# A change to a kernel

A Trainium2 kernel in raw Bass. Each change is traced through the code before it is run; then its result is given, and at the end why.

## The inputs

From the reference program:

~~~python
kernel_name = 'mk_lm_tower_d1_tok_ids768_r4_3c4454'
~~~

The reference program's inputs, by name, type and shape:

~~~text
x: int32 [2, 2048]
L0_tok_color_W: float32 [4, 64]
L0_tok_shape_W: float32 [4, 64]
L0_tok_quantity_W: float32 [4, 64]
L0_tok_special_W: float32 [6, 192]
L0_attn_norm1_w: float32 [192]
L0_attn_in_proj_w: float32 [192, 920]
L0_attn_conv_w: float32 [512, 4]
L0_attn_conv_b: float32 [512]
L0_attn_dt_bias: float32 [24]
L0_attn_A_log: float32 [24]
L0_attn_D: float32 [24]
L0_attn_out_proj_w: float32 [384, 192]
L0_attn_norm2_w: float32 [192]
L0_attn_w_gate: float32 [192, 768]
L0_attn_w_up: float32 [192, 768]
L0_attn_w_down: float32 [768, 192]
L0_ffn_gate_weight: float32 [8, 192]
L0_ffn_gate_bias: float32 [8]
L0_ffn_w1: float32 [8, 128, 192]
L0_ffn_w2: float32 [8, 192, 128]
L0_ffn_w3: float32 [8, 128, 192]
L0_ffn_sw1: float32 [128, 192]
L0_ffn_sw2: float32 [192, 128]
L0_ffn_sw3: float32 [128, 192]
~~~

## The kernel

This version passes the check below. Parts that the changes do not touch are left out, as marked.

~~~python
from contextlib import ExitStack
import concourse.bass as bass
from concourse import mybir
ALU = mybir.AluOpType
ACT = mybir.ActivationFunctionType
AX_X = mybir.AxisListType.X
F32 = mybir.dt.float32
F16 = mybir.dt.float16
BF16 = mybir.dt.bfloat16
I32 = mybir.dt.int32
NB = 2
L = 2048
Q = 128
NC = L // Q
D = 192
DH, DT = 128, D - 128
V = 70
DI = 384
NH, HD = 24, 16
NS = 64
KC = 4
NM = (DI + 2 * NS) // 128
# ... lines 23 to 26 left out
HG = 4
DT_AT = 64
NQ = NH // HG
KT = DI // 128
ZD = DI + NH
# ... lines 32 to 39 left out
assert sorted(h for unit in UNITS for h in unit) == list(range(NH)) and len(UNITS) == NQ
# ... lines 41 to 51 left out
def later(c):
    return not (isinstance(c, int) and c == 0)
# ... lines 54 to 63 left out
def program(nc, tokens, position, vocab_ids, table, weights, norms, conv_w, conv_b, shared_rows, d_skip, w_out, w_down,
            w2, identity, lower_ones, head_rows, pair_rows, spread_rows, out):
    with ExitStack() as ctx:
# ... lines 67 to 92 left out
        wo = sb("wo", [128, DI // 128, D])
# ... lines 94 to 143 left out
        xw = sb("xw", [128, NB, DI])
# ... lines 145 to 148 left out
        state = sb("state", [128, NB, DI])
# ... lines 150 to 195 left out
        bank = [ctx.enter_context(nc.psum_tensor(f"bank{i}", [128, 512], F32)) for i in range(8)]
        p_pair = bank[0:2]
        p_out = bank[2:4]
        p_misc, p_d0, p_d1, p_y = bank[4:8]
        p_d = (p_d0, p_d1)
        in_first, in_small, in_w, in_late = sem("in_first"), sem("in_small"), sem("in_w"), sem("in_late")
# ... lines 202 to 209 left out
        pre_v, front_v, back_v, pre_p, front_p, back_p, back_a = (sem(n) for n in (
            "pre_v", "front_v", "back_v", "pre_p", "front_p", "back_p", "back_a"))
# ... lines 212 to 215 left out
        dx_ready, dn_ready, de_ready, dl_ready, pab_ready = (sem(n) for n in (
            "dx_ready", "dn_ready", "de_ready", "dl_ready", "pab_ready"))
# ... lines 218 to 224 left out
        xt_done = [sem(f"xt_done{b}") for b in range(NB)]
        lj_high, lj_ready = sem("lj_high"), sem("lj_ready")
        xd_ready = [sem(f"xd_ready{b}") for b in range(NB)]
        xk_ready = sem("xk_ready")
        ri_in, sums_out = sem("ri_in"), sem("sums_out")
        NR = NB * NQ
        d_done = sem("d_done")
        e_ready = sem("e_ready")
        m_ready = sem("m_ready")
        yq_done = sem("yq_done")
        xw_ready = [sem(f"xw_ready{b}") for b in range(NB)]
        yi_done = [sem(f"yi_done{b}") for b in range(NB)]
        t1_ready = [sem(f"t1_ready{b}") for b in range(NB)]
        t1_sum = [sem(f"t1_sum{b}") for b in range(NB)]
        sn_done = [sem(f"sn_done{b}") for b in range(NB)]
        s_decayed = [sem(f"s_decayed{b}") for b in range(NB)]
        s_ready = [sem(f"s_ready{b}") for b in range(NB)]
        y_sum = [sem(f"y_sum{b}") for b in range(NB)]
        y_ready = [sem(f"y_ready{b}") for b in range(NB)]
        m_out, hm_ready, rm_ready, vn_ready, vt_done = (sem(n) for n in (
            "m_out", "hm_ready", "rm_ready", "vn_ready", "vt_done"))
        v_hi_ready, v_hi_tail, v_lo_ready, v_lo_tail = (sem(n) for n in (
            "v_hi_ready", "v_hi_tail", "v_lo_ready", "v_lo_tail"))
        gu_done, sg_ready, gt_ready = sem("gu_done"), sem("sg_ready"), sem("gt_ready")
        mlp_done, h1_ready, stat2_ready, r2_ready, xn_ready, xnt_done = (sem(n) for n in (
            "mlp_done", "h1_ready", "stat2_ready", "r2_ready", "xn_ready", "xnt_done"))
        x_hi_ready, x_hi_tail, x_lo_ready, x_lo_tail = (sem(n) for n in (
# ... lines 252 to 258 stand in the diff
        decay_p, xs_first, out_sum = sem("decay_p"), sem("xs_first"), sem("out_sum")
        tap_ready = [sem(f"tap_ready{i}") for i in range(2)]
        zs_ready = [sem(f"zs_ready{i}") for i in range(2)]
        out_written = sem("out_written")
        def settle(eng):
            eng.sem_inc(passed, 1)
        block = ctx.enter_context(nc.Block())
        def run(eng, body):
            body(0, None, None)
            body(1, 0, None)
            body(2, 1, 0)
            with eng.Fori(1, NC - 2) as i:
                body(i + 2, i + 1, i)
            body(None, NC - 1, NC - 2)
            body(None, None, NC - 1)
        @block.sync
        def _(sp):
            def load_weights():
                part = slice(0, COL_G)
                sp.dma_start(w_raw[:, part], weights[0:DH, part]).then_inc(in_w, 16)
                sp.dma_start(wt_raw[0:DT, part], weights[DH:D, part]).then_inc(in_w, 16)
                sp.dma_start(wt_raw[DT:128, part], weights[DH:D, part]).then_inc(in_w, 16)
                sp.dma_start(nrm[:], norms).then_inc(in_w, 16)
            def load_small():
                small = [(cw_[:], conv_w), (cb_[:], conv_b), (shared[:], shared_rows.partition_broadcast(128)),
                         (dsk[:], d_skip), (spread, spread_rows.rearrange("r k f c -> r k (f c)")),
                         (hrows[:], head_rows), (pairs_of[64:128], pair_rows), (upper[:], lower_ones)]
                assert len(small) == N_SMALL
                for dst, src in small:
                    sp.dma_start(dst, src).then_inc(in_small, 16)
            def load(c):
                if later(c):
                    sp.wait_ge(onehot_ready, c)
                settle(sp)
                sp.dma_start(tok[:], tokens[:, bass.ds(c * Q, Q)].partition_broadcast(V)).then_inc(tokens_in, 16)
                if later(c):
                    sp.wait_ge(h0_ready, c)
                settle(sp)
                sp.dma_start(pos[:], position[bass.ds(c * Q, Q), :]).then_inc(position_in, 16)
            def sums_in_rows(c):
                if not later(c):
                    sp.wait_ge(setup_v, SETUP_V)
                sp.wait_ge(lj_ready, c + 1)
                settle(sp)
                sp.dma_start(sums.rearrange("b f r i -> r b f i"), lj[0:64]).then_inc(sums_out, 16)
                sp.wait_ge(sums_out, c * 16 + 16)
                settle(sp)
                if later(c):
                    sp.wait_ge(d_done, c * NR)
                settle(sp)
                for b in range(NB):
                    for f in range(2):
# ... lines 311 to 317 stand in the diff
                if later_chunk(p):
                    load(p)
                if p is not None:
                    sums_in_rows(p)
                if b is not None:
                    store(b)
            def later_chunk(p):
                return p is not None and later(p)
            sp.dma_start(ids[:], vocab_ids).then_inc(in_first, 16)
            sp.dma_start(tab[:], table).then_inc(in_first, 16)
            load(0)
            sp.dma_start(idf[:], identity).then_inc(in_first, 16)
            load_weights()
            load_small()
            rest = slice(COL_G, COLS)
            sp.dma_start(w_raw[:, rest], weights[0:DH, rest]).then_inc(in_late, 16)
            sp.dma_start(wt_raw[0:DT, rest], weights[DH:D, rest]).then_inc(in_late, 16)
            sp.dma_start(wt_raw[DT:128, rest], weights[DH:D, rest]).then_inc(in_late, 16)
            sp.dma_start(wo[:], w_out).then_inc(in_late, 16)
            sp.dma_start(wd[:], w_down).then_inc(in_late, 16)
            sp.dma_start(w2t[:], w2).then_inc(in_late, 16)
            run(sp, body)
            sp.wait_ge(out_written, 16 * NC)
        @block.gpsimd
        def _(pool):
            pool.memset(mhalf[:], -0.5).then_inc(setup_p, 1)
            pool.memset(state[:], 0.0).then_inc(setup_p, 1)
            pool.memset(xr[:, :, :, 0:KC - 1], 0.0).then_inc(setup_p, 1)
# ... lines 346 to 389 left out
            def gate(c, b):
# ... lines 391 to 393 left out
                pool.tensor_tensor(y[:, b], y[:, b], zs[:, :, b, :], ALU.mult).then_inc(y_ready[b], 1)
            def mixed(c):
                pool.wait_ge(back_a, c * 2 + 2)
                settle(pool)
                pool.tensor_scalar(vv[:], ss[:], 1.0 / D, 1e-6, ALU.mult, ALU.add).then_inc(back_p, 1)
                pool.wait_ge(back_p, c + 1)
                pool.tensor_tensor(rm[:], vv[:], mhalf[:], ALU.pow).then_inc(rm_ready, 1)
# ... lines 401 to 430 left out
            def experts(c, p):
                for e in range(NP):
                    pool.wait_ge(weighed, c * NP + e + 1)
# ... lines 434 to 439 left out
                    else:
                        pool.wait_ge(acc_done, c * NP + e)
# ... lines 442 to 447 left out
            def body(p, f, b):
                if f is not None:
                    weighted_x(f, 0)
                if b is not None:
                    mixed(b)
# ... lines 453 to 474 left out
        def _(act):
# ... lines 476 to 480 left out
            def setup_rest():
                act.wait_ge(in_late, 96)
# ... lines 483 to 510 left out
            def gates(c, i):
                t = (slice(0, 2), slice(2, KT))[i]
                act.wait_ge(z_done[i], c + 1)
                if later(c):
                    act.wait_ge(y_ready[1], c)
# ... lines 516 to 554 left out
            def operands(c):
                act.wait_ge(cum_done, c + 1)
                if later(c):
                    act.wait_ge(d_done, c * NR)
                    act.wait_ge(sums_out, c * 16)
                for f in range(2):
                    ins = act.copy(lj[0:32, :, f, :], p_misc[32 * f:32 * (f + 1), 0:NB * Q].rearrange("p (b i) -> p b i", b=NB))
                ins.then_inc(lj_high, 1)
            def decays(c):
                act.wait_ge(lj_ready, c + 1)
                if later(c):
                    act.wait_ge(s_decayed[1], c)
                    act.wait_ge(xw_ready[1], c)
                act.activation(ends[:], p_misc[:, 256:256 + 2 * NB * NH].rearrange("p (k b h) -> p k b h", k=2, b=NB),
                               ACT.Exp, scale=-1.0).then_inc(eend_ready, 1)
                for i, t in ((0, slice(0, 2)), (1, slice(2, KT))):
                    act.wait_ge(cumx_done[i], c + 1)
                    if later(c):
                        act.wait_ge(t1_ready[1], c)
                    act.activation(ecx[:, t], p_d[i][:, 0:(t.stop - t.start) * NB * Q]
                                   .rearrange("p (k b t) -> p k b t", b=NB, t=Q), ACT.Exp, scale=-1.0)\
                        .then_inc(ecx_ready[i], 1)
            def scan(c, b, between):
                for q in range(NQ):
                    if q in between:
                        between[q]()
                    r = b * NQ + q
                    act.wait_ge(d_done, c * NR + r + 1)
                    if later(c) or r - NER + 1 > 0:
# ... lines 584 to 595 stand in the diff
            def mixed_norm(c):
                act.wait_ge(rm_ready, c + 1)
                if later(c):
                    act.wait_ge(vt_done, c)
                for b in range(NB):
                    ins = act.activation(vn[:, b, :], p_out[0][:, b * D:(b + 1) * D], ACT.Copy, scale=rm[:, b:b + 1])
                ins.then_inc(vn_ready, 1)
            def swiglu(c, p):
                for f in range(NF):
                    act.wait_ge(gu_done, c * NF + f + 1)
                    if f >= 2:
                        act.wait_ge(gt_ready, c * NF + f - 1)
                    else:
                        if later(c):
                            act.wait_ge(hh_ready, c * NX)
                    act.activation(sg[:, f % 2, :], p_pair[f % 2][:, 0:NB * Q], ACT.Silu).then_inc(sg_ready, 1)
                    if f == 4 and p is not None:
                        pre_split(p)
            def route(c):
                act.wait_ge(router_done, c + 1)
                if later(c):
                    act.wait_ge(cw_ready, c)
                act.activation(th[:], p_out[0][:, 0:NB * NE].rearrange("p (b e) -> p b e", b=NB), ACT.Tanh, scale=0.5)\
                    .then_inc(th_ready, 1)
            def pre_split(c):
                split(c, ut_done, p_misc, u_h, (z_done[0], 1), u_hi_ready, u_hi_tail)
            def weigh(c, e):
                act.wait_ge(ex_done, c * NX + e + 1)
                if e >= NWT:
                    act.wait_ge(acc_done, c * NP + e - NWT + 1)
                elif later(c):
                    act.wait_ge(acc_done, c * NP)
                p = p_out[(e + 1) % 2]
                if e == 0:
                    act.copy(wt_out[:, 0], p[:, 0:NB * D].rearrange("p (b d) -> p b d", b=NB)).then_inc(weighed, 1)
                    return
                if e == 1:
                    act.wait_ge(cw_ready, c + 1)
                for b in range(NB):
                    ins = act.activation(wt_out[:, e % NWT, b], p[:, b * D:(b + 1) * D], ACT.Copy,
                                         scale=cw[:, b, e - 1:e])
                ins.then_inc(weighed, 1)
            def experts(c, p):
                for e in range(NX):
                    act.wait_ge(h13_done, c * NX + e + 1)
                    if e >= 2:
                        act.wait_ge(hh_ready, c * NX + e - 1)
                    else:
                        act.wait_ge(gt_ready, c * NF + NF - 1 + e)
# ... lines 645 to 651 stand in the diff
                            gates(p, 1)
                            gates(p, 0)
                        if e == 2:
                            convolved_first(p)
                        if e == 3:
                            operands(p)
                        if e == 5:
                            convolved_rest(p)
                        if e == 7:
                            b_on_tokens(p)
                        if e == 8:
                            decays(p)
            def split_v(b):
                split(b, vt_done, p_out[1], v_h, (gu_done, NF), v_hi_ready, v_hi_tail)
            def split_x(b):
# ... lines 667 to 675 stand in the diff
                    act.activation(warm[:], mhalf[:, 0:1], ACT.Silu)
                if f is not None:
                    skipped_x(f)
                if b is not None:
                    swiglu(b, p)
                elif p is not None:
                    if f is not None:
                        setup_rest()
                    pre_split(p)
                if f is not None:
                    scan(f, 1, {})
                if b is not None:
                    if p is not None:
                        softplus(p)
                    split_x(b)
                if p is not None:
                    convolved_in(p)
                if b is not None:
                    experts(b, p)
                elif p is not None:
                    gates(p, 1)
                    gates(p, 0)
                    convolved_first(p)
                    softplus(p)
                    operands(p)
                    convolved_rest(p)
                    b_on_tokens(p)
# ... lines 703 to 705 left out
        def _(ve):
# ... lines 707 to 746 left out
            def setup_rest(part):
                ve.wait_ge(in_late, 96)
# ... lines 749 to 814 left out
            def steps_dt(c):
# ... lines 816 to 818 left out
                ve.tensor_tensor(dx[:], p_out[0][:, DT_AT:DT_AT + NB * NH].rearrange("p (b h) -> p b h", b=NB),
                                 dtb.unsqueeze(1).to_broadcast([128, NB, NH]), ALU.add).then_inc(dx_ready, 1)
                ve.wait_ge(dx_ready, c + 1)
# ... lines 822 to 827 left out
            def operands(c):
                ve.wait_ge(lj_high, c + 1)
                if later(c):
                    ve.wait_ge(d_done, c * NR)
# ... lines 832 to 836 left out
            def scaled_x(c, b):
                ve.wait_ge(xt_done[b], c + 1)
                ve.wait_ge(pab_ready, c + 1)
                if later(c):
                    ve.wait_ge(xw_ready[b], c)
                    ve.wait_ge(yq_done, c * NR)
                blocks = xd[:, b].rearrange("p (g o) (s d) -> p g (o s) d", o=2, s=2)[:, :, 0:4:3, :]
                ve.tensor_tensor(blocks, p_d[b][:, 0:DI].rearrange("p (g o d) -> p g o d", o=2, d=HD),
                                 dt_[:, b, :].rearrange("p (g o) -> p g o", o=2).unsqueeze(3)
                                 .to_broadcast([128, NH // 2, 2, HD]), ALU.mult).then_inc(xd_ready[b], 1)
            def scan(c, b, between):
                for q in range(NQ):
                    r = b * NQ + q
                    ve.wait_ge(e_ready, c * NR + r + 1)
                    if q == 0:
                        ve.wait_ge(gm_ready, c + 1)
                    if later(c) or r - NER + 1 > 0:
                        ve.wait_ge(yq_done, c * NR + r - NER + 1)
                    ve.scalar_tensor_tensor(mr[:, r % NER], er[:, r % NER], 1.0,
                                            gm[:, b, :].unsqueeze(1).to_broadcast([128, HG, Q]), ALU.min, ALU.mult)\
                        .then_inc(m_ready, 1)
                    if q in between:
                        between[q]()
                    if q == (2, 5)[b]:
                        ve.wait_ge(yi_done[b], c + 1)
                        ve.wait_ge(ecx_ready[0], c + 1)
                        ve.wait_ge(ecx_ready[1], c + 1)
                        if later(c):
                            ve.wait_ge(y_sum[b], c)
                        ve.tensor_tensor(t1[:, b], p_misc[:, 0:DI].rearrange("p (k i) -> p k i", k=KT), ecx[:, :, b, :],
                                         ALU.mult).then_inc(t1_ready[b], 1)
            def scanned(c, b):
# ... lines 869 to 875 stand in the diff
                ve.wait_ge(sn_done[b], c + 1)
                ve.wait_ge(s_decayed[b], c + 1)
                ve.tensor_tensor(state[NS:128, b, :], state[NS:128, b, :], p_misc[NS:128, 0:DI], ALU.add).then_inc(s_ready[b], 1)
            def mixed(c):
                ve.wait_ge(vn_ready, c + 1)
                ve.wait_ge(h0_copied, c + 1)
                if later(c):
                    ve.wait_ge(h1_ready, c)
                ve.tensor_tensor(hm[:], p_out[0][:, 0:NB * D].rearrange("p (b d) -> p b d", b=NB), h0[:], ALU.add)\
                    .then_inc(hm_ready, 1)
            def swiglu(c, p):
                for t in range(NF):
                    ve.wait_ge(sg_ready, c * NF + t + 1)
                    if t == 0:
                        if later(c):
                            ve.wait_ge(mlp_done, c)
                    ve.tensor_tensor(gt[:, t, :], sg[:, t % 2, :], p_pair[t % 2][:, NB * Q:2 * NB * Q], ALU.mult)\
                        .then_inc(gt_ready, 1)
                    if p is not None:
                        if t == 1:
                            pre_norm(p)
                        if t == 2:
                            pre_apply(p)
                        if t == 4:
                            pre_split(p)
            def second_input(c):
                back_steps.start()
                ve.wait_ge(mlp_done, c + 1)
                if later(c):
                    ve.wait_ge(acc_done, c * NP)
                ve.tensor_tensor(h1[:], p_out[0][:, 0:NB * D].rearrange("p (b d) -> p b d", b=NB), hm[:], ALU.add)\
# ... lines 907 to 961 left out
                ve.wait_ge(back_v, back_steps.next(c))
                ve.tensor_scalar(g_on[:], g_rank[:].unsqueeze(3).to_broadcast([128, NB, NG, GE]), 1.5, None,
                                 ALU.is_lt).then_inc(back_v, 1)
                back_steps.next(c)
            def route_experts(c, p):
                ranks(c, sv[:], NE, before8, e_gt, e_ge, None, None)
            def route_weights(c):
                on = g_on[:].rearrange("p b g j -> p b (g j)")
                ve.tensor_tensor(e_gt[:], e_gt[:], on.unsqueeze(2).to_broadcast([128, NB, NE, NE]), ALU.mult).then_inc(back_v, 1)
                ve.tensor_tensor(g_sc[:], on, sc[:], ALU.mult).then_inc(back_v, 1)
                back_steps.next(c)
                back_steps.next(c)
                ve.wait_ge(back_v, back_steps.reached(c))
                ve.reduce_sum(e_rank[:], e_gt[:], AX_X).then_inc(back_v, 1)
                ve.wait_ge(back_v, back_steps.next(c))
                ve.scalar_tensor_tensor(e_w[:], e_rank[:], 1.5, g_sc[:], ALU.is_lt, ALU.mult).then_inc(back_v, 1)
                back_steps.next(c)
                ve.wait_ge(back_v, back_steps.reached(c))
                ve.reduce_sum(e_sum[:], e_w[:], AX_X).then_inc(back_v, 1)
                ve.wait_ge(back_v, back_steps.next(c))
                ve.tensor_scalar(e_sum1[:], e_sum[:], 1e-6, None, ALU.add).then_inc(back_v, 1)
                back_steps.next(c)
                ve.wait_ge(back_v, back_steps.reached(c))
                ve.reciprocal(e_inv[:], e_sum1[:]).then_inc(back_v, 1)
                ve.wait_ge(back_v, back_steps.next(c))
                ve.tensor_tensor(cw[:], e_w[:], e_inv[:].unsqueeze(2).to_broadcast([128, NB, NE]), ALU.mult)\
                    .then_inc(cw_ready, 1)
# ... lines 989 to 994 stand in the diff
                    else:
                        if later(c):
                            ve.wait_ge(ex_done, c * NX)
                    ve.tensor_tensor(hh[:, e % NHH, :], sg[:, e % 2, :], p_pair[e % 2][:, NB * Q:2 * NB * Q], ALU.mult)\
                        .then_inc(hh_ready, 1)
                    if e == 0:
                        route_scores(c)
                        route_groups(c, p)
                    if e == 1:
                        route_experts(c, p)
                    if e == 2:
                        route_weights(c)
                    if p is not None:
                        if e == 3:
                            for k in range(1, KC):
                                convolve_tap(p, NM - 1, k)
                        if e == 4:
                            operands(p)
                        if e == 6:
                            scaled_x(p, 0)
# ... lines 1015 to 1028 stand in the diff
                ins.then_inc(out_sum, 1)
            def split_v(b):
                split(b, v_hi_ready, v_hi_tail, p_out[1], v_h, v_l, v_lo_ready, v_lo_tail)
            def split_x(b):
                split(b, x_hi_ready, x_hi_tail, p_out[1], x_h, x_l, x_lo_ready, x_lo_tail)
            def body(p, f, b):
                def mixed_and_tokens():
                    if p is not None:
                        pre_onehot(p)
                    mixed(b)
                if f is not None:
                    scan(f, 0, {} if b is None else {3: mixed_and_tokens})
                elif b is not None:
                    mixed(b)
                if b is not None:
                    split_v(b)
                else:
                    pre_onehot(p)
                if f is not None:
                    new_state(f, 0)
                    scanned(f, 0)
                if b is not None:
                    swiglu(b, p)
                else:
                    pre_norm(p)
                    pre_apply(p)
                    if not later(p):
                        setup_first()
                    pre_split(p)
                if f is not None:
                    scan(f, 1, {} if b is None else {1: lambda: norm2(b), 3: lambda: norm2_apply(b),
# ... lines 1060 to 1099 left out
        def _(pe):
            def split_products(out_, cols, hi, lo, toks, weights_first):
                parts = ((w_hi[:, cols], hi[:, 0, toks]), (wt_hi[:, cols], hi[:, 1, toks]), (w_hi[:, cols], lo[:, toks]),
                         (w_lo[:, cols], hi[:, 0, toks]), (wt_lo[:, cols], hi[:, 1, toks]))
                for i, (w, x) in enumerate(parts):
                    a, b = (w, x) if weights_first else (x, w)
                    ins = pe.matmul(out_, a, b, start=(i == 0), stop=(i == len(parts) - 1))
# ... lines 1107 to 1128 left out
            def project_dt(c, b):
# ... lines 1130 to 1136 left out
                if later(c):
                    pe.wait_ge(dx_ready, c)
# ... lines 1139 to 1141 left out
                for i in range(NB):
                    ins = split_products(p_out[0][:, DT_AT + i * NH:DT_AT + (i + 1) * NH], slice(DI, ZD), u_h, u_l,
                                         slice(i * Q, (i + 1) * Q), False)
                ins.then_inc(dt_done, 1)
            def project_in_x(c):
# ... lines 1147 to 1150 left out
                if later(c):
                    pe.wait_ge(e_ready, c * NR)
# ... lines 1153 to 1211 left out
                for k, halves in enumerate(((0,), (0, 1), (1,))):
                    for f in halves:
                        ins = pe.matmul(p_d[k // 2][:, k % 2 * NB * Q:(k % 2 + 1) * NB * Q], spread16[:, k, f, :],
                                        lj[:, :, f, :], start=(f == halves[0]), stop=(f == halves[-1]))
                    if k >= 1:
                        ins.then_inc(cumx_done[k - 1], 1)
            def exponents(c, r):
                b, q = divmod(r, NQ)
                f = q // (NQ // 2)
                if r == 0 and not later(c):
                    pe.wait_ge(setup_v, SETUP_V)
                if r == 0:
                    pe.wait_ge(ri_in, c * 64 + 64)
                if r < 2:
                    pe.wait_ge(ecx_ready[r], c + 1)
                else:
                    pe.wait_ge(e_ready, c * NR + r - 1)
                heads, step = unit_heads(q)
                of = slice(heads[0] - f * HF, heads[-1] - f * HF + 1, step)
                pe.matmul(p_d[r % 2][:].rearrange("p (h i) -> p h i", h=HG), lj[:, b, f, :], ri[:, b, f, of, :],
                          start=True, stop=True).then_inc(d_done, 1)
            def scan(c, b, between, p=None):
                if b == 0:
                    pe.wait_ge(eend_ready, c + 1)
                    pe.wait_ge(gm_ready, c + 1)
                    pe.wait_ge(bt_ready, c + 1)
                else:
# ... lines 1239 to 1245 stand in the diff
                        pe.wait_ge(m_ready, c * NR + r + 1)
                        heads, _ = unit_heads(q)
                        for h in UNITS[q]:
                            row = h * HD % 128 // 32 * 32
                            k = h * HD // 128
                            ins = pe.matmul(p_y[row:row + 32, k * Q:(k + 1) * Q], xd[:, b, h, :],
                                            mr[:, r % NER, heads.index(h), :], start=(h % 2 == 0), stop=(h % 2 == 1))
                        ins.then_inc(yq_done, 1)
                    if first == 0:
                        state_read(c, b, p)
                    if first + 1 in between:
                        between[first + 1]()
            def state_read(c, b, p):
                if p is not None:
                    pe.wait_ge(u_lo_ready, p + 1)
                    pe.wait_ge(u_lo_tail, p + 1)
                if b == 1:
                    pe.wait_ge(s_ready[0], c + 1)
                if later(c):
                    pe.wait_ge(s_ready[b], c)
                settle(pe)
                for k in range(KT):
                    ins = pe.matmul(p_misc[:, k * Q:(k + 1) * Q], state[:, b, k * 128:(k + 1) * 128], xs[:, KT, b, :],
                                    start=True, stop=True)
                ins.then_inc(yi_done[b], 1)
            def state_share(c, b):
                pe.wait_ge(xw_ready[b], c + 1)
# ... lines 1273 to 1295 stand in the diff
                    pe.wait_ge(w_rest_hi, 4)
                    pe.wait_ge(w_rest_lo, 4)
                pe.wait_ge(v_hi_ready, c + 1)
                pe.wait_ge(v_hi_tail, c + 1)
                pe.wait_ge(v_lo_ready, c + 1)
                pe.wait_ge(v_lo_tail, c + 1)
                pe.wait_ge(hm_ready, c + 1)
                def down(f):
                    pe.wait_ge(gt_ready, c * NF + f + 1)
                    for b in range(NB):
                        ins = pe.matmul(p_out[0][:, b * D:(b + 1) * D], gt[:, f, b * Q:(b + 1) * Q], wd[:, f, :],
                                        start=(f == 0 and b == 0), stop=(f == NF - 1), skip_group_check=True)
                    if f == NF - 1:
                        ins.then_inc(mlp_done, 1)
                for f in range(NF):
                    if f >= 2:
                        pe.wait_ge(gt_ready, c * NF + f - 1)
                    else:
                        if later(c):
                            pe.wait_ge(hh_ready, c * NX)
                    o = p_pair[f % 2]
                    split_products(o[:, 0:NB * Q], slice(COL_G + f * 128, COL_G + (f + 1) * 128), v_h, v_l,
                                   slice(0, NB * Q), True)
                    split_products(o[:, NB * Q:2 * NB * Q], slice(COL_U + f * 128, COL_U + (f + 1) * 128), v_h, v_l,
                                   slice(0, NB * Q), True).then_inc(gu_done, 1)
                    if f == 0 and p is not None:
                        pre_embed(p)
                    if f == 4 and p is not None:
                        pre_turn(p)
                    if f >= 2:
                        down(f - 2)
                down(NF - 2)
                down(NF - 1)
            def turn_x(c):
                pe.wait_ge(xn_ready, c + 1)
                transpose_channels(p_out[1], xn, xnt_done)
            def experts(c, p):
                pe.wait_ge(x_hi_ready, c + 1)
                pe.wait_ge(x_hi_tail, c + 1)
                pe.wait_ge(x_lo_ready, c + 1)
                pe.wait_ge(x_lo_tail, c + 1)
                pe.wait_ge(h1_ready, c + 1)
                settle(pe)
                if p is not None:
                    pe.wait_ge(dx_ready, p + 1)
                for b in range(NB):
                    ins = split_products(p_out[0][:, b * NE:(b + 1) * NE], slice(COL_R, COLS), x_h, x_l,
                                         slice(b * Q, (b + 1) * Q), False)
                ins.then_inc(router_done, 1)
                def down(e):
                    pe.wait_ge(hh_ready, c * NX + e + 1)
# ... lines 1347 to 1353 stand in the diff
                    ins.then_inc(ex_done, 1)
                for e in range(NX):
                    if e >= 2:
                        pe.wait_ge(hh_ready, c * NX + e - 1)
                    else:
                        pe.wait_ge(gt_ready, c * NF + NF - 1 + e)
                    o, col = p_pair[e % 2], COL_E + e * 2 * NI
                    split_products(o[:, 0:NB * Q], slice(col, col + NI), x_h, x_l, slice(0, NB * Q), True)
                    split_products(o[:, NB * Q:2 * NB * Q], slice(col + NI, col + 2 * NI), x_h, x_l,
                                   slice(0, NB * Q), True).then_inc(h13_done, 1)
                    if e >= 2:
                        down(e - 2)
                    if p is not None:
                        if e == 0:
                            project_in_z(p)
                        if e == 2:
                            running_sums(p)
                        if e == 6:
                            scan_operands(p)
                        if e == 7:
                            sums_on_channels(p)
# ... lines 1375 to 1385 stand in the diff
                    turn_v(b)
                if f is not None:
                    state_share(f, 0)
                if b is not None:
                    swiglu(b, p)
                else:
                    pre_embed(p)
                    pre_turn(p)
                def tokens_steps_and_turn():
                    if p is not None:
                        project_dt(p, b)
                    turn_x(b)
                if f is not None:
                    scan(f, 1, {} if b is None else {3: tokens_steps_and_turn}, p)
                elif b is not None:
                    turn_x(b)
                if p is not None:
                    if b is None:
                        project_dt(p, None)
                    project_in_x(p)
                if f is not None:
                    state_share(f, 1)
                if b is not None:
                    experts(b, p)
                elif p is not None:
                    project_in_z(p)
                    running_sums(p)
# ... lines 1413 to 1419 left out
def kernel(x, L0_tok_color_W, L0_tok_shape_W, L0_tok_quantity_W, L0_tok_special_W, L0_attn_norm1_w,
# ... lines 1421 to 1435 left out
    for channel in range(DI):
# ... lines 1437 to 1447 left out
    z, xbc, dt = np.split(np.asarray(L0_attn_in_proj_w), [DI, 2 * DI + 2 * NS], axis=1)
# ... lines 1449 to 1453 left out
    arrays = {
# ... lines 1455 to 1462 left out
        "w_out": np.transpose(np.reshape(L0_attn_out_proj_w, (DI // 128, 128, D)), (1, 0, 2)),
# ... lines 1464 to 1477 left out
~~~

## The check

Each version is built for the chip and then run in the instruction-level simulator with its race detector on. The run must end, and the outputs must be finite and agree with the reference within bounds. A version can fail by a data race, a semaphore race, a deadlock, NaN or inf, wrong values, a read of memory that it has not written, or a refusal by the build. The simulator fills memory that was never written with NaN and refuses most reads of bytes that still belong to an earlier tile.

## Change 1, to the kernel above

~~~diff
--- before.py
+++ after.py
@@ -252,7 +252,8 @@
             "x_hi_ready", "x_hi_tail", "x_lo_ready", "x_lo_tail"))
         router_done, th_ready, cw_ready = sem("router_done"), sem("th_ready"), sem("cw_ready")
         NX = NE + 1
-        NP = NX - 2
+        NP = NX - 4
+        ND = NX - NP
         h13_done, sx_ready, hh_ready, ex_done, acc_done = (sem(n) for n in (
             "h13_done", "sx_ready", "hh_ready", "ex_done", "acc_done"))
         weighed, dt_done = sem("weighed"), sem("dt_done")
@@ -311,7 +312,7 @@
                         sp.dma_start(ri[HF:HF + 4, b, f, :, :],
                                      sums[b, f].rearrange("(g r) i -> g r i", g=4)[:, 0:HF, :]).then_inc(ri_in, 16)
             def store(c):
-                sp.wait_ge(out_sum, c * 2 + 2)
+                sp.wait_ge(out_sum, c * ND + ND)
                 settle(sp)
                 sp.dma_start(out[:, bass.ds(c * Q, Q), :].rearrange("b t d -> t b d"), acc[:]).then_inc(out_written, 16)
             def body(p, f, b):
@@ -584,12 +585,10 @@
                         act.wait_ge(m_ready, c * NR + r - NER + 1)
                     act.activation(er[:, r % NER], p_d[r % 2][:].rearrange("p (h i) -> p h i", h=HG), ACT.Exp)\
                         .then_inc(e_ready, 1)
-            def mixed(c):
-                act.wait_ge(m_out, c + 1)
-                if later(c):
-                    act.wait_ge(rm_ready, c)
-                for b in range(NB):
+            def mixed(c, b):
+                    act.wait_ge(m_out, c * NB + b + 1)
                     if later(c):
+                        act.wait_ge(rm_ready, c)
                         act.wait_ge(back_a, c * 2)
                     act.activation(junk[:, b, :], p_out[0][:, b * D:(b + 1) * D], ACT.Square, accum_out=ss[:, b:b + 1])\
                         .then_inc(back_a, 1)
@@ -645,7 +644,7 @@
                     act.activation(sg[:, e % 2, :], p_pair[e % 2][:, 0:NB * Q], ACT.Silu).then_inc(sx_ready, 1)
                     if e == 0:
                         route(c)
-                    for out_ in {2: (0,), 8: (5, 6)}.get(e, (e - 3,) if e > 3 else ()):
+                    for out_ in {2: (0,), 8: ()}.get(e, (e - 3,) if e > 3 else ()):
                         weigh(c, out_)
                     if p is not None:
                         if e == 1:
@@ -667,9 +666,10 @@
                 split(b, xnt_done, p_out[1], x_h, (h13_done, NX), x_hi_ready, x_hi_tail)
             def body(p, f, b):
                 if f is not None:
-                    scan(f, 0, {} if b is None else {2: lambda: mixed(b), 4: lambda: mixed_norm(b)})
+                    scan(f, 0, {} if b is None else {2: lambda: mixed(b, 0), 3: lambda: mixed(b, 1), 4: lambda: mixed_norm(b)})
                 elif b is not None:
-                    mixed(b)
+                    mixed(b, 0)
+                    mixed(b, 1)
                     mixed_norm(b)
                 if b is not None:
                     split_v(b)
@@ -869,7 +869,7 @@
                 ve.wait_ge(t1_sum[b], c + 1)
                 ve.wait_ge(yq_done, c * NR + (b + 1) * NQ)
                 if later(c):
-                    ve.wait_ge(m_out, c)
+                    ve.wait_ge(m_out, c * NB)
                 ve.tensor_tensor(y[:, b], p_y[:, 0:DI].rearrange("p (k i) -> p k i", k=KT), t1[:, b], ALU.add)\
                     .then_inc(y_sum[b], 1)
             def new_state(c, b):
@@ -989,6 +989,8 @@
                 assert back_steps.n == BACK_V, back_steps.n
             def experts(c, p):
                 for e in range(NX):
+                    if e == NX - 1:
+                        weighed_sum(c, NP)
                     ve.wait_ge(sx_ready, c * NX + e + 1)
                     if e >= NHH:
                         ve.wait_ge(ex_done, c * NX + e - NHH + 1)
@@ -1015,14 +1017,14 @@
                             scaled_x(p, 1)
                         if e == 7:
                             masked_g(p)
-                for e in range(NP, NX):
+                for e in range(NP + 1, NX):
                     weighed_sum(c, e)
             def weighed_sum(c, e):
                 ve.wait_ge(ex_done, c * NX + e + 1)
                 if e == NP:
                     ve.wait_ge(acc_done, c * NP + NP)
                 else:
-                    ve.wait_ge(out_sum, c * 2 + e - NP)
+                    ve.wait_ge(out_sum, c * ND + e - NP)
                 for b in range(NB):
                     ins = ve.scalar_tensor_tensor(acc[:, b], p_out[(e + 1) % 2][:, b * D:(b + 1) * D], cw[:, b, e - 1:e],
                                                   acc[:, b], ALU.mult, ALU.add)
@@ -1239,7 +1241,7 @@
                     pe.wait_ge(y_sum[0], c + 1)
                 for first in range(0, NQ, 2):
                     for q in (first, first + 1):
-                        if b * NQ + q + 2 < NR:
+                        if 3 < b * NQ + q + 2 < NR:
                             exponents(c, b * NQ + q + 2)
                     for q in (first, first + 1):
                         r = b * NQ + q
@@ -1273,23 +1275,22 @@
                 pe.wait_ge(t1_ready[b], c + 1)
                 settle(pe)
                 pe.matmul(p_misc[:, 0:DI], bt[:, b, :], xw[:, b, :], start=True, stop=True).then_inc(sn_done[b], 1)
-            def project_out(c):
-                if not later(c):
-                    pe.wait_ge(in_late, 96)
-                    pe.wait_ge(dx_ready, 2)
-                pe.wait_ge(y_ready[0], c + 1)
-                pe.wait_ge(y_ready[1], c + 1)
-                if later(c):
-                    pe.wait_ge(out_sum, c * 2 - 1)
-                for b in range(NB):
-                    for k in range(DI // 128):
-                        ins = pe.matmul(p_out[0][:, b * D:(b + 1) * D], y[:, b, k, :], wo[:, k, :],
-                                        start=(k == 0), stop=(k == DI // 128 - 1))
+            def project_out(c, b):
+                if b == 0:
+                    if not later(c):
+                        pe.wait_ge(in_late, 96)
+                        pe.wait_ge(dx_ready, 2)
+                    if later(c):
+                        pe.wait_ge(out_sum, c * ND - 1)
+                pe.wait_ge(y_ready[b], c + 1)
+                for k in range(DI // 128):
+                    ins = pe.matmul(p_out[0][:, b * D:(b + 1) * D], y[:, b, k, :], wo[:, k, :],
+                                    start=(k == 0), stop=(k == DI // 128 - 1))
                 ins.then_inc(m_out, 1)
             def turn_v(c):
                 pe.wait_ge(vn_ready, c + 1)
                 if later(c):
-                    pe.wait_ge(out_sum, c * 2)
+                    pe.wait_ge(out_sum, c * ND)
                 transpose_channels(p_out[1], vn, vt_done)
             def swiglu(c, p):
                 if not later(c):
@@ -1347,7 +1348,10 @@
                     if e == 1:
                         pe.wait_ge(th_ready, c + 1)
                     if e >= 2:
-                        pe.wait_ge(weighed, c * NP + e - 1)
+                        if e - 2 < NP:
+                            pe.wait_ge(weighed, c * NP + e - 1)
+                        else:
+                            pe.wait_ge(out_sum, c * ND + e - 1 - NP)
                     for b in range(NB):
                         ins = pe.matmul(p_out[(e + 1) % 2][:, b * D:(b + 1) * D], hh[:, e % NHH, b * Q:(b + 1) * Q],
                                         w2t[:, e, :], start=True, stop=True)
@@ -1375,11 +1379,17 @@
                 down(NX - 2)
                 down(NX - 1)
             def body(p, f, b):
-                if b is not None:
-                    project_out(b)
                 if f is not None:
                     exponents(f, 0)
                     exponents(f, 1)
+                if b is not None:
+                    project_out(b, 0)
+                if f is not None:
+                    exponents(f, 2)
+                if b is not None:
+                    project_out(b, 1)
+                if f is not None:
+                    exponents(f, 3)
                 if f is not None:
                     scan(f, 0, {} if b is None else {3: lambda: turn_v(b)})
                 elif b is not None:
~~~

### Trace

1. The hunks in order.
   - NP goes from NX-2 to NX-4, and ND = NX-NP is new. `store` waits `out_sum` at c*ND+ND.
   - ACT `mixed` takes b and waits `m_out` at c*NB+b+1. It reads `p_out[0]` columns b*D:(b+1)*D into `junk` and `ss`.
   - ACT drops weigh(5) and weigh(6). ACT body calls mixed(b,0) at q=2 and mixed(b,1) at q=3.
   - VE `scanned` waits `m_out` at c*NB. VE calls weighed_sum(c,NP) before the last hh, and the rest after the loop. The `out_sum` arithmetic uses ND.
   - PE `scan` skips exponents 2 and 3. `project_out` takes b, with `m_out` incremented once per b. `turn_v` waits on another `out_sum` value, and expert `down` waits on `out_sum` instead of `weighed` for its last two experts. PE body interleaves exponents 0 to 3 with the two projections.

2. Expert numbers. `{..., 8: ...}` and `down(NX - 1)`, with `e == 8` as the last trip, give NX=9, so NP=5 and ND=4. ACT weighs 0 at e=2, 1 at e=4, 2 at e=5, 3 at e=6, 4 at e=7 and nothing at e=8. That is five `weighed` increments per chunk. Pool runs range(5) and waits c*5+e+1, up to c*5+5. The counts agree. Pool's inner lines are partly left out.

3. Is each expert bank free before `down` rewrites it? The bank is `p_out[(e+1)%2]`.
   - down(6) takes bank index 1 and waits `weighed` at c*5+5, which is weigh(4), the last reader of index 1.
   - down(7) takes index 0 and waits `out_sum` at c*4+1, which is weighed_sum(5), the reader of index 0.
   - down(8) waits c*4+2, which is weighed_sum(6), index 1.
   
   Each wait names the reader of its own bank, so this closes.

4. Can VE's early weighed_sum(c,5) stall the ring? It needs `ex_done` c*9+6, from down(5) in PE trip 7. That needs hh of 5 and `weighed` c*5+4, from ACT trip 6. It also needs `acc_done` c*5+5, which needs weigh(4) in ACT trip 7, behind down(4) in PE trip 6. None of these needs hh of 8. PE trip 8 needs `hh_ready` c*9+7, the hh of 6, already issued by VE. On the printed lines no cycle forms.

5. The accumulation on `acc`. weighed_sum(5) waits all five `acc_done`. Then 6, 7 and 8 wait `out_sum` at c*4+1, +2 and +3, each the preceding sum. Those are completion waits, which the Trainium skill's Vector engine page asks for on a same-engine read after write. `store` waits c*4+4. The order of `acc` holds.

6. Across chunks: `project_out` waits `out_sum` at c*4-1, the sum of expert 7, the last reader of `p_out[0]`. `turn_v` waits c*4, the sum of expert 8 on `p_out[1]`. Chunk 1 gives 3 and 4. Both values fit.

7. Exponents. PE now issues r=0, 1, 2, 3 before `scan(f,0)`. In that scan q=0 and q=1 give 2 and 3, which `3 < ...` rejects, and q=2 gives 4. With b=1 the values start at NQ+2=8, and 12 is rejected as before. Each r is issued once. exponents(2) waits `e_ready` c*12+1, so `p_d[0]` has been read. exponents(3) waits c*12+2 for `p_d[1]`. The set and order of r are right.

8. Does the interleaving deadlock? ACT produces e for r=0 and 1, then waits `m_out` c*2+1. PE issues projection 0 before exponents(2), so that is met. ACT then does r=2. At q=3 it waits `m_out` c*2+2, from projection 1, which needs only e of r=0 and `y_ready[1]` of the previous chunk, as the old body start did. PE does not wait for mixed(b,1) anywhere before it. No cycle shows.

9. `scanned(c,b)` overwrites `y[:, b]` after `m_out` c*2, both projections of chunk c-1. At c=1 this is 2. The reads of y are over.

10. Now bank `p_out[0]` is split between two projections. Here `project_out(c,0)` writes columns 0:192 and `project_out(c,1)` writes 192:384, 128 partitions each, in the same 2 KiB bank (384*4 = 1536 bytes). The second `start` clears has_written bits, but group 0 has already stopped and its data stay. The values are safe.

11. Who reads that bank between the two? ACT has `act.wait_ge(m_out, c * NB + b + 1)` with b=0, so for chunk 0 it passes at 1, and the Square reads `p_out[0][:, 0:D]`. Does PE wait for that read before projection 1? Its waits are `pe.wait_ge(y_ready[b], c + 1)` and, through exponents(2), `e_ready` c*12+1. That increment comes from ACT's exp of r=0, issued before the Square, so it says nothing about the Square. No `back_a` wait stands on PE. In the other direction the Square waits for `m_out` 1, not 2. Thus the PE write of columns 192:384 and the ACT read of columns 0:192 are unordered. The bytes are disjoint, but bank and quadrants are the same. The Trainium skill's PSUM page says that TensorE-write against ScalarE-read on one bank and quadrant raises `PSUM_COLLISION` even at disjoint columns, and that guarding must be by bank.

12. Can it happen in time? In steady bodies ACT's exp of r=1 lies between, which may hide it unless `y_ready[1]` is late. In body(2,1,0), projection 1 may also trail. In the tail body(None, None, 15), f is None: PE issues project_out(15,0) and project_out(15,1) back to back, with only `y_ready[1]` 16 between. Projection 0 also waits `out_sum` 59, very late in the previous body, when the y of chunk 15 is likely ready. ACT calls mixed(15,0) directly, released at `m_out` 31, while projection 1 streams its three matmuls. The accesses meet. The old code waited for one increment after both halves, so it had no such window.

13. mixed(b,1) waits for both projections, and the later readers in `mixed_norm` follow `rm_ready`, which needs both squares. Only the first square is exposed.

14. Weighing: expert counts, exponents and y reuse hold. The one unclosed place is ACT's first Square against PE's second projection in `p_out[0]`, unordered in every chunk and nearly simultaneous in the tail. The forecast is a race report for a PSUM bank conflict. The doubt is whether the checker orders by bank rather than by bytes.

Verdict before the run: it fails with a data race (chance of passing: 17 in 100).

### Result

The version failed with a data race.

~~~text
PsumBankConflict: PSUM bank conflict (core 0): Activation READ(bank2) and the earlier PE WRITE(bank2) both use PSUM bank 2, partitions 0-31, and nothing orders them: the earlier instruction is PE instruction #235 and engine Activation is only synchronized with PE instructions through #231.
Prior Instruction I-2984 :  PE Matmult out=[dt.float32@bank2_set+192:[[512, 128], [1, 192]]] in=[dt.float32@wo_set+384:[[576, 128], [1, 192]], dt.float32@y_set+640:[[768, 128], [1, 128]]] start_tensor_calc=False stop_tensor_calc=True tile_size=(128, 128) tile_position=(0, 0)  update:S[m_out]++1
Current Instruction I-750 : ACT Activation wait:S[m_out]>=1 out=[dt.bfloat16@junk_set:[[384, 128], [1, 192]], dt.float32@ss_set:[[2, 128], [1, 1]]] in=[dt.float32@bank2_set:[[512, 128], [1, 192]], 0, 1, 0] func=ActivationFunctionType.Square  update:S[back_a]++1
~~~

## Trying a fix

Step 11 found it. The prior Matmult, PE #235, writes `bank2_set+192`, the second projection; the current Square waits `m_out` 1 and reads bank 2, synchronized only through #231. Projection 1 has to wait for Square 0's `back_a`, which keeps the split.

~~~diff
--- before.py
+++ after.py
@@ -1284,4 +1284,6 @@
                         pe.wait_ge(out_sum, c * ND - 1)
                 pe.wait_ge(y_ready[b], c + 1)
+                if b == 1:
+                    pe.wait_ge(back_a, c * NB + 1)
                 for k in range(DI // 128):
                     ins = pe.matmul(p_out[0][:, b * D:(b + 1) * D], y[:, b, k, :], wo[:, k, :],
~~~

Square 0 makes `back_a` c*2+1, so projection 1 starts after its read; Square 1 follows projection 1 through `m_out` c*2+2. The new risk is a cycle: Square 0 needs projection 0 and the exponentials of r=0 and 1, all of which PE has served before this wait, so none appears. The uncounted `back_a` increment comes after the wait. A hidden fault in left-out lines, such as Pool's use of `acc`, remains possible. Chance of passing: 85 in 100.

The patched version passed the check.

The run confirms that projection 1 behind `back_a` c*2+1 passes the check and builds no deadlock; the patched version was not run on a chip. The patch cures the fault: the Square's read is complete before the bank is written again. It gives up the overlap of Square 0 with projection 1, and `exponents(f, 3)` queues behind that wait too. The per-half `m_out` counts stay. The printed lines show no other place to mend.

## Why change 1 failed

The rule goes by bank and partition quadrant, not by bytes: the Trainium skill's PSUM page measures TensorE-write against ScalarE-read at disjoint columns as `PSUM_COLLISION`, with mostly wrong read data when they overlap. Before the change `m_out` rose once, after both halves, so no Square could start beside a projection. A chip would be exposed too; this kernel's overlap on a chip was not run.

The trace in hindsight. Step 11 decided it, and the run of the patched version bears it out.

Step 11 leaves one index unclear. It takes chunk 0 for the Square and names "`e_ready` c*12+1" as PE's wait. `project_out` takes b and `exponents` takes f, so the c in that wait is f's chunk, and in body(2, 1, 0) the wait is 1*12+1 = 13. The step's conclusion holds, since the exponential of r=0 of f precedes the Square.

Step 12 dwelt on the tail; the reported pair is `m_out>=1`, chunk 0, whose body it mentioned only as "may also trail". Its likelihood of overlap was a guess.

The first result settles step 14's doubt: the checker orders by bank. The counts of `acc_done` in steps 4 and 5 rest on Pool's increments, which stand in left-out lines.

To carry over. When a matmul result that lies in one PSUM bank is split into parts with a semaphore increment each, check whether another engine reads a finished part while PE may still write another; disjoint columns do not separate them, so a wait must order that read against every write to that bank and quadrant, on the reader's side or on PE's.
